# A change to a kernel

A Trainium2 kernel in Tile. Each change is traced through the code before it is run; then its result is given, and at the end why.

## The inputs

The reference program's inputs, by name, type and shape:

~~~text
L0_attn_x: float32 [2, 1024, 512]
L0_attn_Wq: float32 [512, 512]
L0_attn_bq: float32 [512]
L0_attn_Wkv: float32 [512, 128]
L0_attn_bkv: float32 [128]
L0_ffn_w1: float32 [1408, 512]
L0_ffn_w2: float32 [1408, 512]
L0_ffn_w3: float32 [512, 1408]
L1_attn_q_w: float32 [512, 512]
L1_attn_kv_w: float32 [256, 512]
L1_attn_c_w: float32 [512, 512]
L1_ffn_w_gate: float32 [512, 2048]
L1_ffn_w_up: float32 [512, 2048]
L1_ffn_w_down: float32 [2048, 512]
~~~

## The kernel

This version passes the check below. Parts that the changes do not touch are left out, as marked.

~~~python
import math
from contextlib import ExitStack
import concourse.bass as bass
import concourse.tile as tile
from concourse import mybir
from concourse.masks import make_causal_mask, make_identity
from concourse._compat import with_exitstack
F32 = mybir.dt.float32
BF16 = mybir.dt.bfloat16
F32R = mybir.dt.float32r
I32 = mybir.dt.int32
AF = mybir.ActivationFunctionType
ALU = mybir.AluOpType
AX = mybir.AxisListType
PSUM = bass.MemoryType.PSUM
P = 128
GT = 4
EPS_LN = 1e-5
@with_exitstack
def two_layer_sandwich(
    ctx: ExitStack,
    tc: tile.TileContext,
# ... lines 23 to 41 left out
):
    nc = tc.nc
    B, T, D = x.shape
    NT = B * T // P
    NG = NT // GT
    TB = T // P
    DC = D // P
    GW = GT * P
    H0 = f0_w1.shape[1]
    HC = H0 // P
    NS = f1_wd.shape[0]
    FF = NS * 4 * P
    xf = x.flatten_outer_dims().rearrange("(t p) d -> p t d", p=P)
    of = out.flatten_outer_dims().rearrange("(t p) d -> p t d", p=P)
    keep = ctx.enter_context(tc.tile_pool(name="keep", bufs=1))
    ps = ctx.enter_context(tc.tile_pool(name="ps", bufs=4, space=PSUM))
    n_o, n_ring = [0], [0]
    def ps_a(name):
        return ps.tile([P, 512], F32, tag="a", name=name)
    def ps_v(name):
        return ps.tile([P, 512], F32, tag="v", name=name, bufs=1)
    def ps_o(name):
        n_o[0] += 1
        if n_o[0] % 4 == 0:
            return ps_v(name)
        return ps.tile([P, 512], F32, tag="o", name=name, bufs=3)
    def ring(name, dtype=F32, shape=(P, 512)):
        n_ring[0] += 1
        if (n_ring[0] - 1) % 7 % 2:
            return ps.tile(list(shape), dtype, tag="o", name=name, bufs=3)
        return ps.tile(list(shape), dtype, tag="a", name=name)
    def ring8(name):
        n_ring[0] += 1
        k = (n_ring[0] - 1) % 8
        if k == 7:
            return ps_v(name)
        if k % 2:
            return ps.tile([P, 512], F32, tag="o", name=name, bufs=3)
        return ps_a(name)
    bank = [ps_a]
    ident = keep.tile([P, P], F32, tag="ident", name="ident")
    make_identity(nc, ident)
    ones = keep.tile([P, P], F32, tag="ones", name="ones")
    nc.gpsimd.memset(ones, 1.0)
    eps_t = keep.tile([P, 1], F32, tag="eps", name="eps_t")
    nc.gpsimd.memset(eps_t, EPS_LN)
    warm = keep.tile([P, 1], F32, tag="warm", name="warm")
    nc.scalar.activation(warm, eps_t, AF.Sqrt)
    x_sb = keep.tile([P, NT, D], F32, tag="x", name="x_sb")
    aw_stack, l0_stack, p0_stack = ExitStack(), ExitStack(), ExitStack()
    p0 = p0_stack.enter_context(tc.tile_pool(name="p0", bufs=1, side="right"))
    w0 = l0_stack.enter_context(tc.tile_pool(name="w0", bufs=1))
    s0 = l0_stack.enter_context(tc.tile_pool(name="s0", bufs=2))
    wq0 = p0.tile([P, DC, D], F32, tag="wq0", name="wq0")
    nc.scalar.dma_start(out=wq0, in_=a0_wq.rearrange("(c p) f -> p c f", p=P))
    wkv0 = p0.tile([P, DC, P], F32, tag="wkv0", name="wkv0")
    nc.scalar.dma_start(out=wkv0, in_=a0_wkv.rearrange("(c p) f -> p c f", p=P))
    w1 = w0.tile([P, DC, H0], F32R, tag="w1", name="w1")
    w2 = w0.tile([P, DC, H0], F32R, tag="w2", name="w2")
    w3 = w0.tile([P, HC, D], F32R, tag="w3", name="w3")
    def big(name, dtype):
        return s0.tile([P, DC * H0], dtype, tag="raw", name=name)
    def load_x(t0, t1):
        for t in range(t0, t1):
            nc.sync.dma_start(out=x_sb[:, t, :], in_=xf[:, t, :])
    def load_w(src, name):
        raw = big(f"raw_{name}", F32)
        s = src.rearrange("(c p) f -> p c f", p=P)
        n, f = s.shape[1:]
        for c in range(0, n, max(1, n // DC)):
            e = min(n, c + max(1, n // DC))
            nc.sync.dma_start(
                out=raw[:, c * f : e * f].rearrange("p (c f) -> p c f", f=f), in_=s[:, c:e, :]
            )
        return raw
    load_x(0, GT)
    bias = p0.tile([64, D + P], F32R, tag="bias", name="bias")
    ones_r = p0.tile([64, P], F32R, tag="ones_r", name="ones_r")
    braw = s0.tile([P, 2 * GW], F32, tag="hl", name="braw", bufs=4)[:64, : D + P]
    bhi = s0.tile([P, 2 * GW], F32R, tag="hl", name="bhi", bufs=4)[:64, : D + P]
# ... lines 122 to 133 left out
    def ln_stats(pool, srcs, name, roots=True):
        n = len(srcs)
        st = pool.tile([P, n, 6], F32, tag=f"st{n}", name=f"st_{name}")
        mv = pool.tile([P, n, 2], F32, tag=f"mv{n}", name=f"mv_{name}", bufs=4)
        rs = pool.tile([P, n], F32, tag=f"rs{n}", name=f"rs_{name}", bufs=4)
# ... lines 139 to 146 left out
    def inverse_root(pool, mv, n, name, rs=None):
        if rs is None:
            rs = pool.tile([P, n], F32, tag=f"rs{n}", name=f"rs_{name}", bufs=4)
        v = pool.tile([P, 2, n], F32, tag=f"nv{n}", name=f"nv_{name}", bufs=1)
        y = pool.tile([P, n], I32, tag=f"ny{n}", name=f"ny_{name}", bufs=1)
# ... lines 152 to 155 left out
        for _ in range(3):
# ... lines 157 to 160 left out
    def ln_apply(dst, src, mv, rs, k):
        nc.vector.tensor_scalar(
            dst, src, mv[:, k, 0:1], rs[:, k : k + 1], ALU.subtract, ALU.mult
        )
    def minus_mean(pool, mv, rs, n):
        nb = pool.tile([P, n], F32, tag=f"nb{n}", name=f"nb{n}", bufs=4)
        nc.vector.scalar_tensor_tensor(nb, mv[:, :, 0], -1.0, rs, ALU.mult, ALU.mult)
        return nb
    def transpose4(src, pt):
        for c in range(4):
            nc.tensor.transpose(pt[:, c * P : (c + 1) * P], src[:, c * P : (c + 1) * P], ident)
    def ln_residual(pool, src, t, name):
        mv, rs = ln_stats(pool, [src], name)
        tmp = pool.tile([P, D], F32, tag="tmp", name=f"tmp_{name}")
        ln_apply(tmp, src, mv, rs, 0)
        nc.gpsimd.tensor_tensor(x_sb[:, t, :], x_sb[:, t, :], tmp, ALU.add)
    NGRP, HPG, HD = 4, 8, 16
    NA = NGRP * HPG
    full = [P, NGRP, HPG, HD]
    ln0, scs, kvs = {}, {}, {}
    def l0_stats(g, ks=range(GT)):
        srcs = [x_sb[:, GT * g + k, :] for k in ks]
        mv, rs = ln_stats(s0, srcs, f"a0_{g}_{ks[0]}")
        for n, k in enumerate(ks):
            ln0[GT * g + k] = (mv, rs, n)
    xTs = {}
    def l0_pre(t):
        xn = s0.tile([P, D], F32, tag="xn", name=f"xna_{t}")
        ln_apply(xn, x_sb[:, t, :], *ln0.pop(t))
        pt = ps_o(f"pt_a0_{t}")
        transpose4(xn, pt)
        xTs[t] = p0.tile([P, DC, P], F32, tag="xT", name=f"xT_{t}", bufs=2)
        nc.scalar.copy(xTs[t].rearrange("p c t -> p (c t)"), pt)
    def l0_post(t):
# ... lines 195 to 200 left out
        kv = p0.tile([P, NGRP, 2, HD], F32, tag="kv", name=f"kv_{t}", bufs=NT - GT)
        nc.scalar.copy(kv.rearrange("p g s d -> p (g s d)"), pkv[:, :P])
        qk = p0.tile([P, NGRP, HPG, HD], F32, tag="qk", name=f"qk_{t}", bufs=2)
# ... lines 204 to 208 left out
        if k == 0:
            scs[g] = p0.tile([P, GT * NA, 1], F32, tag="sc", name=f"sc_{g}", bufs=NG)
# ... lines 211 to 215 left out
    def l0_softmax(g):
        sc = scs.pop(g)
        mx = p0.tile([P, GT * NA], F32, tag="mx", name=f"mx_{g}", bufs=1)
        nc.vector.tensor_reduce(mx, sc, AX.X, ALU.max)
        at = p0.tile([P, GT * NA, 1], F32, tag="at", name=f"at_{g}", bufs=1)
        nc.vector.tensor_tensor(at, sc, mx.unsqueeze(2), ALU.subtract)
        nc.scalar.activation(at, at, AF.Exp, scale=1.0 / math.sqrt(HD))
        sm = p0.tile([P, GT * NA], F32, tag="mx", name=f"sm_{g}", bufs=1)
        nc.vector.tensor_reduce(sm, at, AX.X, ALU.add)
        nc.vector.reciprocal(sm, sm)
        nc.vector.tensor_tensor(at, at, sm.unsqueeze(2), ALU.mult)
        return at
    def l0_values(g, at):
        x = Half()
        x.ao = []
        for k in range(GT):
            ao = p0.tile([P, D], F32, tag="ao", name=f"ao_{g}_{k}", bufs=GT)
# ... lines 233 to 242 left out
    def l0_add(g, x):
        for k in range(GT):
            ln_apply(x.ao[k], x.ao[k], x.mv, x.rs, k)
            xt = x_sb[:, GT * g + k, :]
            nc.gpsimd.tensor_tensor(xt, xt, x.ao[k], ALU.add)
    class Half:
        pass
    NQC = H0
    def junk_tile(name):
        return s0.tile([P, 2, GW], F32, tag="hl", name=name, bufs=4).rearrange("p s t -> p (s t)").bitcast(BF16)
    def quant_sums(raw, name):
        part = s0.tile([P, DC], F32, tag="part", name=f"part_{name}")
        for c in range(DC):
            nc.scalar.activation(
                junk_tile(f"abs_{name}_{c}")[:, :NQC], raw[:, c * NQC : (c + 1) * NQC], AF.Abs,
                accum_out=part[:, c : c + 1],
            )
        return part
    def quant_limits(part, name, pt):
        nc.tensor.matmul(pt[:, :DC], ones, part, start=True, stop=True)
        tot = s0.tile([P, 1], F32, tag="tot", name=f"tot_{name}")
        nc.vector.tensor_reduce(tot, pt[:, :DC], AX.X, ALU.add)
        th = s0.tile([P, 2], F32, tag="th", name=f"th_{name}", bufs=3)
        half = 0.5 / (P * DC * NQC)
        nc.vector.tensor_scalar(th[:, 0:1], tot, half, 0.5e-8, ALU.mult, ALU.add)
        nc.vector.tensor_scalar(th[:, 1:2], th[:, 0:1], -1.0, None, ALU.mult)
        return th
    def quant_apply(wt, raw, th, c):
        w = raw[:, c * NQC : (c + 1) * NQC]
        neg = junk_tile(f"neg_{c}")[:, :NQC]
        nc.vector.tensor_scalar(neg, w, th[:, 1:2], None, ALU.is_lt)
        nc.vector.scalar_tensor_tensor(
            wt.rearrange("p c f -> p (c f)")[:, c * NQC : (c + 1) * NQC],
            w, th[:, 0:1], neg, ALU.is_gt, ALU.subtract,
        )
    def l0_xT_stats(g):
        x = Half()
        x.g = g
        x.mv, x.rs = ln_stats(s0, [x_sb[:, GT * g + k, :] for k in range(GT)], f"f0_{g}")
        x.T = big(f"xTg_{g}", F32R)[:, : 2 * DC * GW].rearrange("p (s c t) -> p s c t", s=2, c=DC)
        x.n = {}
        return x
    def l0_xT_norm(x, k):
        x.n[k] = s0.tile([P, D], F32, tag="xn", name=f"xnf_{x.g}_{k}")
        ln_apply(x.n[k], x_sb[:, GT * x.g + k, :], x.mv, x.rs, k)
    def l0_xT(x, ks, pts):
        for k, pt in zip(ks, pts):
            transpose4(x.n.pop(k), pt)
        for k, pt in zip(ks, pts):
            src = pt.rearrange("p (c t) -> p c t", c=DC)
            cols = slice(k * P, (k + 1) * P)
            nc.scalar.copy(x.T[:, 0, :, cols], src)
            nc.vector.tensor_tensor(
                x.T[:, 1, :, cols], src, x.T[:, 0, :, cols].bitcast(F32), ALU.subtract
            )
    def l0_hidden(g, hc, xT):
# ... lines 299 to 307 left out
        h = s0.tile([P, GW], F32, tag="h", name=f"h0_{g}_{hc}")
        nc.scalar.activation(h, p1, AF.Sigmoid)
        nc.vector.tensor_tensor(h, h, p2, ALU.mult)
        hl = s0.tile([P, 2, GW], F32R, tag="hl", name=f"hl0_{g}_{hc}", bufs=4)
# ... lines 312 to 315 left out
    def l0_out(g, hc, hl):
# ... lines 317 to 324 left out
        if hc == HC - 1:
            po = pos0.pop(g)
            last = g == NG - 1
            pool = aw if last else s0
            mv, rs = ln_stats(pool, po, f"f0o_{g}")
            if last:
                nb = minus_mean(aw, mv, rs, GT)
            for k in range(GT):
                tmp = pool.tile([P, D], F32, tag="xn", name=f"tmp_{g}_{k}", bufs=2)
                if last and k % 2:
                    nc.scalar.activation(
                        tmp, po[k], AF.Identity, scale=rs[:, k : k + 1], bias=nb[:, k : k + 1]
                    )
                else:
                    ln_apply(tmp, po[k], mv, rs, k)
                xt = x_sb[:, GT * g + k, :]
                nc.gpsimd.tensor_tensor(xt, xt, tmp, ALU.add)
    NU = FF // (2 * P)
    HW = GW // 2
    dw = ctx.enter_context(tc.tile_pool(name="dw", bufs=2 * NU, space=bass.MemoryType.DRAM))
    kept, kept_down, pieces = {}, {}, []
    def left_piece(pool, tag, bufs, n, i):
        w = pool.tile([P, 8, 2, P], F32, tag=tag, name=f"wl_{n}_{i}", bufs=bufs)
        nc.sync.dma_start(
            out=w[:, 0:4].rearrange("p b c m -> p (b c m)"), in_=(f1_wg, f1_wu)[i][n]
        )
        kept[n, i] = dw.tile([P, 4, 2, P], F32, tag="kept", name=f"kept_{n}_{i}")
        a11, a12, a22, a21, s1_, s2_, s4_ = (w[:, k] for k in range(7))
        return kept[n, i], w, (
            (s1_, a21, a22, ALU.add), (s2_, s1_, a11, ALU.subtract),
            (a21, a11, a21, ALU.subtract), (s4_, a12, s2_, ALU.subtract),
        )
    def right_piece(pool, tag, bufs, S, j):
        w = pool.tile([P, 8, HW], F32, tag=tag, name=f"wr_{S}_{j}", bufs=bufs)
        nc.sync.dma_start(
            out=w[:, 0:4], in_=f1_wd[S].rearrange("p (b j d) -> p b j d", b=4, j=2)[:, :, j, :]
        )
        if j == 0:
            kept_down[S] = dw.tile([P, 4, 2, HW], F32, tag="keptd", name=f"keptd_{S}", bufs=NS)
        b11, b21, b22, b12, t1, t2, t4 = (w[:, k] for k in range(7))
        return kept_down[S][:, :, j, :], w, (
            (t1, b12, b11, ALU.subtract), (t2, b22, t1, ALU.subtract),
            (b12, b22, b12, ALU.subtract), (t4, b21, t2, ALU.subtract),
        )
# ... lines 369 to 371 left out
    def begin_piece(pool, tag, bufs):
        f, a, b = pieces.pop(0)
        begun.append(f(pool, tag, bufs, a, b))
    def end_piece(k=None):
        if begun:
            to, w, ops = begun[0]
            for op in ops if k is None else ops[k : k + 1]:
                nc.gpsimd.tensor_tensor(*op)
            if k is None or k == 3:
                nc.gpsimd.dma_start(out=to, in_=w[:, 3:7])
                begun.pop(0)
    NH, NKV, DK = 16, 4, 32
    REP = NH // NKV
    QK = D + NKV * DK
    NQ = T // GW
    dq = ctx.enter_context(
        tc.tile_pool(name="dq", bufs=B * NQ, space=bass.MemoryType.DRAM)
    )
    def transposed(src, pt, n=4):
        for c in range(n):
            nc.tensor.transpose(pt[:, c * P : (c + 1) * P], src[:, c * P : (c + 1) * P], ident)
# ... lines 393 to 396 left out
    def a1_start(b):
        st = Batch()
        st.b = b
        st.d, st.k, st.v = {}, {}, {}
        st.ln = {}
        st.oT = {}
        return st
    done = {}
    batches = {}
    def batch(b):
        if b not in batches:
            batches[b] = a1_start(b)
        return batches[b]
    def a1_stats(st, G):
        tiles = [x_sb[:, st.b * TB + G * GT + k, :] for k in range(GT)]
        mv, rs = ln_stats(aw, tiles, f"a1_{st.b}_{G}", roots=False)
        st.ln[G] = mv, rs, minus_mean(aw, mv, rs, GT)
    waiting_adds = []
    hold_adds = [False]
    def soon(f):
        if hold_adds[0]:
            waiting_adds.append(f)
        else:
            f()
    def flush():
        while waiting_adds:
            waiting_adds.pop(0)()
    def project_parts(st, i, on_act=False):
        nm = f"{st.b}_{i}"
        h = Task()
        G, ig = divmod(i, GT)
        cols = slice(ig * P, (ig + 1) * P)
        def first():
            if ig == 0:
                st.d[G] = dq.tile([2, P, NKV + 1, GW], F32, tag="dq", name=f"dq_{nm}")
                pool = aw if st.b == 0 else s1
                st.v[G] = pool.tile([P, GT, NKV * DK], F32, tag="v", name=f"v_{nm}", bufs=NQ)
                if G not in st.ln:
                    a1_stats(st, G)
            mv, rs, nb = st.ln[G]
            xn = aw.tile([P, D], F32, tag="xn", name=f"xn1_{nm}", bufs=2)
            if on_act:
# ... lines 439 to 441 left out
                )
            else:
                ln_apply(xn, x_sb[:, st.b * TB + i, :], mv, rs, ig)
            pt = bank[0](f"pxt_{nm}")
            transposed(xn, pt)
            h.xT = aw.tile([P, DC, P], F32, tag="xT", name=f"xT1_{nm}", bufs=2)
            nc.scalar.copy(h.xT.rearrange("p c t -> p (c t)"), pt)
        def second():
# ... lines 450 to 455 left out
            for c in range(DC):
# ... lines 457 to 459 left out
                )
            nc.scalar.copy(st.v[G][:, ig, :], pkv[:, NKV * DK : 2 * NKV * DK])
            h.ra = aw.tile([P, NH + NKV, DK], F32, tag="ra", name=f"ra_{nm}", bufs=2)
            rbs = [
                aw.tile([P, NKV, DK], F32, tag="rbk", name=f"rbk_{nm}"),
                aw.tile([P, D], F32, tag="xn", name=f"rbq_{nm}", bufs=2)
                .rearrange("p (h f) -> p h f", f=DK),
            ]
            for h0, n, ps_qk, ct, sit, rb_h in (
                (NH, NKV, pkv, cos_t, sin_t, rbs[0]), (0, NH, pq, cosq_t, sinq_t, rbs[1])
            ):
                src = ps_qk[:, : n * DK].rearrange("p (h f) -> p h f", f=DK)
# ... lines 472 to 482 left out
        def third():
# ... lines 484 to 488 left out
            hi, lo = [
                aw.tile([P, NKV + 1, P], F32R, tag=f"hl{n}", name=f"hl{n}_{nm}") for n in range(2)
            ]
            for pt, c0, c1 in ((pk, NKV, NKV + 1), (pq, 0, NKV)):
                src = pt[:, : (c1 - c0) * P].rearrange("p (c t) -> p c t", t=P)
                nc.scalar.copy(hi[:, c0:c1, :], src)
# ... lines 495 to 500 left out
    with tc.manual_schedule(engines={mybir.EngineType.PE, mybir.EngineType.Pool}):
# ... lines 502 to 527 left out
        l0_pre(7)
        at = l0_softmax(0)
        l0_post(6)
        l0_pre(8)
        ao = l0_values(0, at)
        l0_post(7)
        l0_pre(9)
        l0_add(0, ao)
        l0_post(8)
        l0_pre(10)
        l0_stats(3)
        l0_post(9)
        l0_pre(11)
        quant_apply(w2, raw2, th2, 0)
        l0_post(10)
        xs = l0_xT_stats(0)
        l0_pre(12)
        quant_apply(w2, raw2, th2, 1)
        l0_post(11)
        l0_pre(13)
        quant_apply(w2, raw2, th2, 2)
        l0_post(12)
        l0_pre(14)
        quant_apply(w2, raw2, th2, 3)
        part3 = quant_sums(raw3, "w3")
        l0_post(13)
        l0_pre(15)
        l0_xT_norm(xs, 0)
        l0_xT_norm(xs, 1)
        l0_post(14)
        l0_xT(xs, (0, 1), [ps_o(f"pt_f0_{k}") for k in (0, 1)])
        l0_xT_norm(xs, 2)
        l0_xT_norm(xs, 3)
        th3 = quant_limits(part3, "w3", ps_o("psum_w3"))
        l0_post(15)
        l0_xT(xs, (2, 3), [ps_o(f"pt_f0_{k}") for k in (2, 3)])
        pend = []
        def outs(n):
            for _ in range(n):
                l0_out(*pend.pop(0))
        for g in range(NG):
            nxt = None
            for hc in range(HC):
                pend.append((g, hc, l0_hidden(g, hc, xs.T)))
                if g == 0 and hc == 0:
                    for c in range(DC):
                        quant_apply(w3, raw3, th3, c)
                if g == NG - 1 and hc == HC - 1:
                    parts[GT][1]()
                    parts[GT + 1][0]()
                    parts[GT + 1][1]()
                    parts[GT + 2][0]()
                if hc == HC - 1:
                    outs(2)
                elif hc != 2 and (g > 0 or hc > 2):
                    outs(1)
                if g + 1 < NG:
                    if hc == 2:
                        at = l0_softmax(g + 1)
                        ao = l0_values(g + 1, at)
                    if hc == 3:
                        l0_add(g + 1, ao)
                    if hc == 4:
                        nxt = l0_xT_stats(g + 1)
                    if hc in (6, 7):
                        for k in (0, 1):
                            l0_xT_norm(nxt, 2 * (hc - 6) + k)
                    if hc in (7, 8):
                        ks = (2 * (hc - 7), 2 * (hc - 7) + 1)
                        l0_xT(nxt, ks, [ps_a(f"pt_f{g + 1}_{k}") for k in ks])
                else:
                    if hc == 0:
                        for G in range(NQ):
                            a1_stats(batch(0), G)
                        parts = [project_parts(batch(0), i, on_act=i > GT + 1) for i in range(TB)]
                    if 1 <= hc <= 2 * GT:
                        if hc % 2:
                            parts[hc // 2][0]()
                            if hc > 1:
                                parts[hc // 2 - 1][2]()
                        else:
                            parts[hc // 2 - 1][1]()
                    elif hc == 2 * GT + 1:
                        parts[GT - 1][2]()
                        done[0] = GT
                        parts[GT][0]()
                step = HC * g + hc
                if step <= HC * (NG - 2) + 3:
                    if step % 3 == 2:
                        end_piece()
                    elif step % 3 == 0 and step < HC * (NG - 2) + 2:
                        begin_piece(p0, "wq0", 1)
                if g == NG - 2 and hc == 4:
                    p0_stack.close()
                    aw = aw_stack.enter_context(tc.tile_pool(name="aw", bufs=1, side="right"))
                    wq1 = aw.tile([P, DC, D], F32, tag="wq1", name="wq1")
                    wkv1 = aw.tile([P, DC, 256], F32, tag="wkv1", name="wkv1")
                    nc.sync.dma_start(out=wq1, in_=a1_wq.rearrange("(c p) f -> p c f", p=P))
                    nc.sync.dma_start(out=wkv1, in_=a1_wkv.rearrange("(c p) f -> p c f", p=P))
                    cos_t = aw.tile([P, TB, 32], F32, tag="cos", name="cos_t")
                    sin_t = aw.tile([P, TB, 32], F32, tag="sin", name="sin_t")
                    nc.sync.dma_start(out=cos_t, in_=rope_cos.rearrange("(t p) f -> p t f", p=P))
                    nc.sync.dma_start(out=sin_t, in_=rope_sin.rearrange("(t p) f -> p t f", p=P))
                    cosq_t = aw.tile([P, TB, 32], F32, tag="cosq", name="cosq_t")
                    sinq_t = aw.tile([P, TB, 32], F32, tag="sinq", name="sinq_t")
                    nc.sync.dma_start(out=cosq_t, in_=ropeq_cos.rearrange("(t p) f -> p t f", p=P))
                    nc.sync.dma_start(out=sinq_t, in_=ropeq_sin.rearrange("(t p) f -> p t f", p=P))
            xs = nxt
        outs(len(pend))
    l0_stack.close()
    at_stack = ExitStack()
    wc_pool = at_stack.enter_context(tc.tile_pool(name="wc", bufs=1))
    s1 = at_stack.enter_context(tc.tile_pool(name="s1", bufs=2))
    wc1 = wc_pool.tile([P, DC, D], F32, tag="wc1", name="wc1")
    nc.sync.dma_start(out=wc1, in_=a1_wc.rearrange("(c p) f -> p c f", p=P))
    identb = wc_pool.tile([P, P], BF16, tag="identb", name="identb")
    nc.vector.tensor_copy(identb, ident)
    cmaskb = wc_pool.tile([P, P], BF16, tag="cmaskb", name="cmaskb")
    cmask = s1.tile([P, D], F32, tag="xn", name="cmask", bufs=1)[:, :P]
    make_causal_mask(nc, cmask, mask_val=-3.0e38)
    nc.vector.tensor_copy(cmaskb, cmask)
    onesb = wc_pool.tile([P, P], BF16, tag="onesb", name="onesb")
    nc.gpsimd.memset(onesb, 1.0)
    pms = []
    for k in range(2):
        pm = wc_pool.tile([P, GT, REP, DK], BF16, tag=f"pm{k}", name=f"pm{k}")
        nc.gpsimd.memset(pm, 0.0)
        pms.append(pm)
    n_pm = 0
    def in_pieces(m, name):
        nonlocal n_pm
        pm = pms[n_pm % 2]
        n_pm += 1
        r1 = s1.tile([P, GT, REP], F32, tag="r1", name=f"r1_{name}")
        nc.vector.tensor_copy(pm[:, :, :, 0], m)
        nc.vector.tensor_tensor(r1, m, pm[:, :, :, 0], ALU.subtract)
        nc.vector.tensor_copy(pm[:, :, :, 1], r1)
        nc.vector.tensor_tensor(pm[:, :, :, 2], r1, pm[:, :, :, 1], ALU.subtract)
        return pm
    def pieces_T(pm, name):
        pt = ring(f"pmt_{name}", BF16, (P, GT, P))
        for ii in range(GT):
            nc.tensor.transpose(pt[:, ii, :], pm[:, ii, :, :].rearrange("p r f -> p (r f)"), identb)
        mT = s1.tile([P, GW], BF16, tag="mT", name=f"mT_{name}")
        nc.scalar.copy(mT, pt.rearrange("p i t -> p (i t)"))
        return mT
    def load_q(tk):
        tk.q = s1.tile([P, REP, GW], F32, tag="q4", name=f"q4_{tk.nm}", bufs=4)
        src = tk.st.d[tk.Q][:, :, tk.g, :].rearrange("s (r d) t -> s d r t", r=REP)
        for blk in range(4):
            nc.sync.dma_start(out=tk.q[blk * DK : (blk + 1) * DK], in_=src[blk % 2])
    def load_k(st, G):
        st.k[G] = s1.tile([P, NKV, GW], F32, tag="k4", name=f"k4_{st.b}_{G}", bufs=3)
        src = st.d[G][:, :, NKV, :].rearrange("s (g d) t -> s d g t", g=NKV)
        for blk in range(4):
            nc.sync.dma_start(out=st.k[G][blk * DK : (blk + 1) * DK], in_=src[blk // 2])
    def score_step(tk, ii, ch, heads):
        st, g, i = tk.st, tk.g, GT * tk.Q + ii
        k0 = ch * GW
        k1 = min(k0 + GW, (i + 1) * P)
        w = k1 - k0
        for r in heads:
            pa = ring(f"psc_{tk.nm}_{ii}_{ch}_{r}")
            nc.tensor.matmul(
                pa[:, :w], tk.q.bitcast(F32R)[:, r, ii * P : (ii + 1) * P],
                st.k[ch].bitcast(F32R)[:, g, :w],
                start=True, stop=True,
            )
            if k1 == (i + 1) * P:
                nc.tensor.matmul(
                    pa[:, w - P : w], identb, cmaskb, start=False, stop=True,
                    skip_group_check=True,
                )
            mx = tk.mx[:, ii, r, ch : ch + 1]
            nc.vector.tensor_reduce(mx, pa[:, :w], AX.X, ALU.max, negate=True)
            junk = s1.tile(
                [P, GW], BF16, tag="junk", name=f"junk_{tk.nm}_{ii}_{ch}_{r}", bufs=3
            )
            nc.scalar.activation(
                junk[:, :w], pa[:, :w], AF.Exp, bias=mx, accum_out=tk.sm[:, ii, r, ch : ch + 1]
            )
    LN2, R2 = math.log(2.0), math.sqrt(2.0)
    def minus_log(v, m, name):
        def tmp(tag, dtype=F32):
            return s1.tile([P, GT, REP], dtype, tag=tag, name=f"{tag}_{name}", bufs=1)
        vi = v.bitcast(I32)
        e, f = tmp("lge", I32), tmp("lgf", I32)
        ef, z, z2, p = tmp("lgw"), tmp("lgz"), tmp("lgy"), tmp("lgp")
        nc.vector.tensor_scalar(e, vi, 23, None, ALU.logical_shift_right)
        nc.vector.tensor_scalar(
            f, vi, 0x7FFFFF, 0x3F800000, ALU.bitwise_and, ALU.bitwise_or
        )
        fr = f.bitcast(F32)
        nc.vector.tensor_scalar(ef, e, -LN2, 126.5 * LN2, ALU.mult, ALU.add)
        nc.vector.tensor_scalar(z, fr, R2, None, ALU.add)
        nc.vector.reciprocal(z, z)
        nc.vector.scalar_tensor_tensor(z, fr, R2, z, ALU.subtract, ALU.mult)
        nc.vector.tensor_tensor(z2, z, z, ALU.mult)
        nc.vector.tensor_scalar(p, z2, 1.0 / 9.0, 1.0 / 7.0, ALU.mult, ALU.add)
        nc.vector.tensor_tensor(p, p, z2, ALU.mult)
        nc.vector.scalar_tensor_tensor(p, p, 1.0 / 5.0, z2, ALU.add, ALU.mult)
        nc.vector.scalar_tensor_tensor(p, p, 1.0 / 3.0, z2, ALU.add, ALU.mult)
        nc.vector.scalar_tensor_tensor(p, p, 1.0, z, ALU.add, ALU.mult)
        nc.vector.scalar_tensor_tensor(ef, p, -2.0, ef, ALU.mult, ALU.add)
        nc.vector.tensor_tensor(ef, ef, m, ALU.add)
        return ef
    def shifts(tk):
        m, sm = tk.mx[:, :, :, 0], tk.sm[:, :, :, 0]
        if tk.Q > 0:
            n = tk.Q + 1
            m = s1.tile([P, GT, REP], F32, tag="mfin", name=f"mfin_{tk.nm}")
            nc.vector.tensor_reduce(m, tk.mx[:, :, :, :n], AX.X, ALU.min)
            d = s1.tile([P, GT, REP, n], F32, tag="md", name=f"md_{tk.nm}")
            nc.vector.tensor_tensor(
                d, m.unsqueeze(3).to_broadcast([P, GT, REP, n]), tk.mx[:, :, :, :n], ALU.subtract
            )
            nc.scalar.activation(d, d, AF.Exp)
            nc.vector.tensor_tensor(d, d, tk.sm[:, :, :, :n], ALU.mult)
            sm = s1.tile([P, GT, REP], F32, tag="sfin", name=f"sfin_{tk.nm}")
            nc.vector.tensor_reduce(sm, d, AX.X, ALU.add)
        tk.pm = in_pieces(minus_log(sm, m, tk.nm), tk.nm)
    def maxima_T(tk):
        tk.mT = pieces_T(tk.pm, tk.nm)
    def prob_step(tk, j):
        st, g = tk.st, tk.g
        jj = j - GT * tk.Q
        c0 = max(jj, 0) * P
        pas = [ring(f"pst_{tk.nm}_{j}_{r}") for r in range(REP)]
        for r in range(REP):
            nc.tensor.matmul(
                pas[r][:, c0:],
                st.k[j // GT].bitcast(F32R)[:, g, (j % GT) * P : (j % GT + 1) * P],
                tk.q.bitcast(F32R)[:, r, c0:], start=True, stop=False,
            )
        for r in range(REP):
            rows = slice(DK * r, DK * r + DK)
            nc.tensor.matmul(
                pas[r][:, c0:], onesb[rows, :], tk.mT[rows, c0:], start=False, stop=True
            )
        for pr in range(2):
            p = s1.tile([P, 2, GW], F32, tag="pT", name=f"pT_{tk.nm}_{j}_{pr}", bufs=4)
            for e in range(2):
                nc.scalar.activation(p[:, e, c0:], pas[2 * pr + e][:, c0:], AF.Exp)
            if jj >= 0:
                nc.gpsimd.affine_select(
                    out=p[:, :, c0 : c0 + P], in_=p[:, :, c0 : c0 + P],
                    compare_op=ALU.is_ge, fill=0.0, base=0,
                    pattern=[[0, 2], [1, P]], channel_multiplier=-1,
                )
            tk.pT[j, pr] = p
    def value_step(tk, j):
        st, g = tk.st, tk.g
        c0 = max(j - GT * tk.Q, 0) * P
        last = GT * tk.Q + GT - 1
        if j == 0:
            tk.po = ps_v(f"po_{tk.nm}")
        for r in range(REP):
            nc.tensor.matmul(
                tk.po[DK * r : DK * r + DK, c0:], st.v[j // GT][:, j % GT, g * DK : (g + 1) * DK],
                tk.pT[j, r // 2][:, r % 2, c0:], start=(j == 0), stop=(j == last),
            )
        del tk.pT[j, 0], tk.pT[j, 1]
        if j == last:
            if g == 0:
                st.oT[tk.Q] = s1.tile([P, NKV, GW], F32, tag="oT", name=f"oT_{tk.nm}", bufs=1)
            nc.vector.tensor_copy(st.oT[tk.Q][:, g, :], tk.po)
    def output_parts(st, Q):
        def part(ii):
            nm = f"{st.b}_{Q}_{ii}"
            py = ring(f"py_{nm}")
            for c in range(DC):
                nc.tensor.matmul(
                    py, st.oT[Q][:, c, ii * P : (ii + 1) * P], wc1[:, c, :],
                    start=(c == 0), stop=(c == DC - 1),
                )
            mv, rs = ln_stats(s1, [py], f"y_{nm}", roots=False)
            xt = x_sb[:, st.b * TB + GT * Q + ii, :]
            tmp = s1.tile([P, D], F32, tag="xn", name=f"tmpy_{nm}", bufs=1)
            ln_apply(tmp, py, mv, rs, 0)
            soon(lambda: nc.gpsimd.tensor_tensor(xt, xt, tmp, ALU.add))
        return [lambda ii=ii: part(ii) for ii in range(GT)]
    tw = aw_stack.enter_context(tc.tile_pool(name="tw", bufs=1, side="right"))
    tasks = []
    for b in range(B):
        for Q in range(NQ):
            for g in range(NKV):
                tk = Task()
                tk.b, tk.Q, tk.g, tk.n, tk.nm = b, Q, g, len(tasks), f"{b}_{Q}_{g}"
                tk.pT = {}
                tasks.append(tk)
    due = {}
    def later(step, parts, apart=1):
        for k, f in enumerate(parts):
            due.setdefault(step + k * apart, []).append(f)
    w1a = None
    derived = {}
    def load_unit(n):
        derived[n] = []
        for i, src in enumerate((f1_wg, f1_wu)):
            pool = w1b if n % 3 == 2 else w1a
            w = pool.tile(
                [P, 7, 2, P], F32, tag="w7", name=f"w7_{n}_{i}", bufs=2 if n % 3 == 2 else 4
            )
            nc.sync.dma_start(
                out=w[:, 0:3].rearrange("p b c m -> p (b c m)"), in_=src[n % NU][:, : 6 * P]
            )
            nc.sync.dma_start(out=w[:, 3:7], in_=kept[n % NU, i])
            derived[n].append([w[:, k] for k in range(7)])
    def sides(xT, xd):
        b11, b12 = xT[:, 0:2, :HW], xT[:, 0:2, HW:]
        b21, b22 = xT[:, 2:4, :HW], xT[:, 2:4, HW:]
        nc.vector.tensor_tensor(xd[:, 0], b12, b11, ALU.subtract)
        nc.vector.tensor_tensor(xd[:, 1], b22, xd[:, 0], ALU.subtract)
        nc.vector.tensor_tensor(b12, b22, b12, ALU.subtract)
        nc.vector.tensor_tensor(xd[:, 2], b21, xd[:, 1], ALU.subtract)
        return (b11, b21, b22, xd[:, 0], xd[:, 1], b12, xd[:, 2])
    loaded = [0]
    def finish(b, i):
        done[b] = i + 1
    def load_upto(n):
        while loaded[0] < min(n, len(tasks)):
            tk = tasks[loaded[0]]
            tk.st = batch(tk.b)
            if done.get(tk.b, 0) < GT * (tk.Q + 1):
                return
            if tk.g == 0:
                load_k(tk.st, tk.Q)
            load_q(tk)
            loaded[0] += 1
    with tc.manual_schedule(engines={mybir.EngineType.PE, mybir.EngineType.Pool}):
        s_steps = [
            (tk, ii, ch)
            for tk in tasks for ii in range(GT) for ch in range(tk.Q + 1)
        ]
        t_steps = [(tk, j) for tk in tasks for j in range(GT * tk.Q + GT)]
        first, s_end, n = {}, {}, 0
        for tk in tasks:
            first[tk.n] = n
            n += GT * (tk.Q + 1)
            s_end[tk.n] = n
        pos = 0
        def scores_up_to(n, step, between=lambda: None):
            nonlocal pos
            while pos < min(n, len(s_steps)):
                tk, ii, ch = s_steps[pos]
                if ii == 0 and ch == 0:
                    load_upto(tk.n + 2)
                    assert loaded[0] > tk.n
                    tk.mx = s1.tile([P, GT, REP, NQ], F32, tag="mxs", name=f"mxs_{tk.nm}", bufs=3)
                    tk.sm = s1.tile([P, GT, REP, NQ], F32, tag="sms", name=f"sms_{tk.nm}", bufs=3)
                score_step(tk, ii, ch, range(0, 2))
                between()
                score_step(tk, ii, ch, range(2, REP))
                pos += 1
                if pos == s_end[tk.n]:
                    shifts(tk)
                    later(first[tk.n] - 1, [lambda tk=tk: maxima_T(tk)])
        RATE = 4.0 / 3.0
        def wanted(step):
            return max(
                math.ceil(
                    s_end[tk.n]
                    - RATE * max(0, first[tk.n] - min(5, 3 + tk.n // 2) - step)
                )
                for tk in tasks
            )
        load_upto(2)
        parts[GT][2]()
        finish(0, GT)
        parts[GT + 2][1]()
        parts[GT + 1][2]()
        finish(0, GT + 1)
        bank[0] = ring
        parts[GT + 3][0]()
        scores_up_to(1, -2)
        parts[GT + 3][1]()
        parts[GT + 2][2]()
        finish(0, GT + 2)
        scores_up_to(2, -2)
        parts[GT + 3][2]()
        finish(0, GT + 3)
        scores_up_to(s_end[0], -2)
        scores_up_to(wanted(-1), -1)
        for f in due.pop(-1):
            f()
        n1 = first[NQ * NKV]
        begins = [(1, i, 1+2*i) for i in range(TB)]
        for b, i, at in begins:
            hold = []
            def begin(b=b, i=i, hold=hold):
                hold.extend(project_parts(batch(b), i))
                hold[0]()
            def end(b=b, i=i, hold=hold):
                hold[2]()
                finish(b, i)
            later(at, [begin, lambda hold=hold: hold[1](), flush, end])
        for k in range(len(pieces)):
            later(2 + 4 * k, [lambda: begin_piece(tw, "w8", 2)])
            for i in range(4):
                later(4 + 4 * k + i, [lambda i=i: end_piece(i)])
        assert 4 * len(pieces) + 8 <= len(t_steps) - 3 * GT * NQ
        f1_first = Task()
        def f1_begin():
            nonlocal w1a
            aw_stack.close()
            w1a = ctx.enter_context(tc.tile_pool(name="w1a", bufs=1, side="right"))
            load_unit(0)
            load_unit(1)
            f1_first.xT = w1a.tile([P, DC, GW], F32, tag="xT", name="xTg1_0")
            f1_first.xd = w1a.tile([P, 3, 2, HW], F32, tag="xd", name="xdg1_0")
            f1_first.mv, f1_first.rs = ln_stats(s1, [x_sb[:, k, :] for k in range(GT)], "f1_0", roots=False)
        def f1_tile(k):
            xn = s1.tile([P, D], F32, tag="xn", name=f"xnf1_{k}", bufs=1)
            ln_apply(xn, x_sb[:, k, :], f1_first.mv, f1_first.rs, k)
            pt = ring(f"ptf1_{k}")
            transposed(xn, pt)
            nc.scalar.copy(
                f1_first.xT[:, :, k * P : (k + 1) * P],
                pt.rearrange("p (c t) -> p c t", c=DC),
            )
            if k == GT - 1:
                f1_first.B = sides(f1_first.xT, f1_first.xd)
        later(len(t_steps) - 3 * GT * NQ, [f1_begin])
        for k in range(GT):
            later(len(t_steps) - GT * NQ + k, [lambda k=k: f1_tile(k)])
        prev = []
        def values(step):
            if len(prev) < 2 and step < len(t_steps):
                return
            ptk, pj = prev.pop(0)
            value_step(ptk, pj)
            if pj == GT * ptk.Q + GT - 1 and ptk.g == NKV - 1:
                later(step + 1, output_parts(ptk.st, ptk.Q))
        for step, (tk, j) in enumerate(t_steps):
            hold_adds[0] = True
            prob_step(tk, j)
            flush()
            prev.append((tk, j))
            waiting = [lambda: values(step)]
            def between():
                while waiting:
                    waiting.pop()()
            scores_up_to(wanted(step), step, between)
            between()
            for f in due.pop(step, []):
                f()
        values(len(t_steps))
        while due:
            step = min(due)
            flush()
            for f in due.pop(step):
                f()
        flush()
    at_stack.close()
    w1b = ctx.enter_context(tc.tile_pool(name="w1b", bufs=1))
    s2 = ctx.enter_context(tc.tile_pool(name="s2", bufs=2))
    down = {}
    def load_down(g, S):
        w = w1b.tile([P, 7, 2, HW], F32, tag="wd7", name=f"wd7_{g}_{S}", bufs=2)
        nc.sync.dma_start(
            out=w[:, 0:3].rearrange("p b j d -> p (b j d)"), in_=f1_wd[S][:, : 3 * D]
        )
        nc.sync.dma_start(out=w[:, 3:7], in_=kept_down[S])
        down[g, S] = [w[:, k] for k in range(7)]
    chain, slots = [], [0]
    last = [None]
    def fill(items, n=6):
        chain.extend(items)
        slots[0] = n
    def choose(all=False):
        share = sum(w for w, _ in chain) / max(1, slots[0])
        slots[0] -= 1
        while chain and (all or share > 0.2):
            w, f = chain.pop(0)
            f()
            share -= w
    def product(p, a, b, first=False):
        for c in range(2):
            nc.tensor.matmul(
                p, a[:, c, :], b[:, c, :], start=(first and c == 0), stop=(c == 1),
                skip_group_check=not first,
            )
    def add(d, p):
        nc.vector.tensor_tensor(d, d, p, ALU.add)
    def f1_unit(u, nm, B, w, h, ab, then):
        b11, b21, b22, t1, t2, t3, t4 = B
        gate = w1a.tile([P, 2, GW], F32, tag="gate", name=f"gate_{nm}", bufs=2)
        p5 = w1a.tile([P, 2, HW], F32, tag="p5", name=f"p5_{nm}", bufs=1)
        hu = h.rearrange("p (i u) t -> p u i t", u=2)[:, u]
        au = ab.rearrange("p (i u) t -> p u i t", u=2)[:, u]
        dst = (gate, hu)
        prior = last[0]
        banks = {
            n: [ring8(f"p{n}1_{nm}_{i}")[:, :HW] for i in "gu"]
            for n in ("acb" if prior else "bca")
        }
        pa, pb, pc = banks["a"], banks["b"], banks["c"]
        for i in range(2):
            product(pb[i], w[i][0], b11, first=True)
            nc.scalar.copy(dst[i][:, 0, :HW], pb[i])
            product(pc[i], w[i][4], t1, first=True)
            nc.scalar.copy(p5[:, i, :], pc[i])
            if i == 0 and prior:
                prior.sigmoid()
        if prior:
            prior.multiply()
        choose()
        for i in range(2):
            product(pb[i], w[i][5], t2)
            nc.scalar.copy(dst[i][:, 0, HW:], pb[i])
            product(pa[i], w[i][1], b21, first=True)
            add(dst[i][:, 0, :HW], pa[i])
        if prior:
            prior.size()
        choose()
        for i in range(2):
            product(pb[i], w[i][3], t3)
            nc.scalar.copy(dst[i][:, 1, HW:], pb[i])
            product(pc[i], w[i][6], b22)
            add(dst[i][:, 0, HW:], pc[i])
            add(dst[i][:, 1, HW:], p5[:, i, :])
        choose()
        for i in range(2):
            product(pb[i], w[i][2], t4)
            nc.scalar.copy(dst[i][:, 1, :HW], pb[i])
        me = last[0] = Task()
        me.sigmoid = lambda: nc.scalar.activation(au, gate, AF.Sigmoid)
        def multiply():
            nc.vector.tensor_tensor(gate, gate, au, ALU.mult)
            nc.vector.tensor_tensor(hu, hu, gate, ALU.mult)
        def size():
            nc.scalar.activation(au, hu, AF.Abs)
            if u == 1:
                fill(then(choice(nm, h, ab)))
        me.multiply, me.size = multiply, size
    def f1_hidden(g, S, B, then):
        pool = w1a if S == 0 else s2
        h = pool.tile([P, 4, GW], F32, tag=f"h{S}", name=f"h1_{g}_{S}", bufs=1)
        ab = s2.tile([P, 4, GW], F32, tag="ab", name=f"ab_{g}_{S}", bufs=1)
        for u in range(2):
            n = NU * g + 2 * S + u
            if n + 2 < NU * NG:
                load_unit(n + 2)
            if S < 2 and u == 1:
                load_down(g, S)
            f1_unit(u, f"{g}_{S}_{u}", B, derived.pop(n), h, ab, then)
        return h
    def choice(nm, h, ab):
        ops = []
        def op2(us, *a):
            ops.append((us, lambda: nc.vector.tensor_tensor(*a)))
        g1 = s2.tile([P, 3, GW], BF16, tag="g1", name=f"g1_{nm}", bufs=1)
        g2 = s2.tile([P, 2, GW], BF16, tag="g2", name=f"g2_{nm}", bufs=1)
        g3 = s2.tile([P, GW], BF16, tag="g3", name=f"g3_{nm}", bufs=1)
        op2(1.8, g1, ab[:, 0:3, :], ab[:, 1:4, :], ALU.is_ge)
        op2(1.2, g2, ab[:, 0:2, :], ab[:, 2:4, :], ALU.is_ge)
        op2(0.7, g3, ab[:, 0, :], ab[:, 3, :], ALU.is_ge)
        sa = s2.tile([P, 2, GW], BF16, tag="sa", name=f"sa_{nm}", bufs=1)
        sb = s2.tile([P, 2, GW], BF16, tag="sb", name=f"sb_{nm}", bufs=1)
        op2(0.7, sa, g1[:, 0:2, :], g2, ALU.add)
        op2(0.7, sb, g1[:, 1:3, :], g2, ALU.add)
        op2(0.4, sa[:, 0, :], sa[:, 0, :], g3, ALU.add)
        op2(0.4, sa[:, 1, :], sa[:, 1, :], g1[:, 0, :], ALU.subtract)
        op2(0.4, sb[:, 0, :], g1[:, 2, :], sb[:, 0, :], ALU.subtract)
        op2(0.4, sb[:, 1, :], sb[:, 1, :], g3, ALU.add)
        for j, (s, lim, op) in enumerate((
            (sa[:, 0, :], 2.0, ALU.is_ge), (sa[:, 1, :], 1.0, ALU.is_ge),
            (sb[:, 0, :], 0.0, ALU.is_ge), (sb[:, 1, :], 1.0, ALU.is_le),
        )):
            ops.append((0.7, lambda j=j, s=s, lim=lim, op=op: nc.vector.scalar_tensor_tensor(
                h[:, j, :], s, lim, h[:, j, :], op, ALU.mult
            )))
        return ops
    sums = {}
    def token_sums(g, S, h):
        x = s2.tile([P, 3, 2, HW], F32, tag="hx", name=f"hx_{g}_{S}")
        a11, a12 = h[:, 0:2, :HW], h[:, 2:4, :HW]
        a21, a22 = h[:, 0:2, HW:], h[:, 2:4, HW:]
        sums[S] = (a11, a12, a22, a21, x[:, 0], x[:, 1], x[:, 2])
        return [
            (0.7, lambda a=a: nc.vector.tensor_tensor(*a)) for a in (
                (x[:, 0], a21, a22, ALU.add), (x[:, 1], x[:, 0], a11, ALU.subtract),
                (a21, a11, a21, ALU.subtract), (x[:, 2], a12, x[:, 1], ALU.subtract),
            )
        ]
    def run(items):
        for _, f in items:
            f()
    def f1_down(g, S, k, acc):
        a11, a12, a22, s3_, s1_, s2_, s4_ = sums[S]
        b11, b21, b22, t3, t1, t2, t4 = down[g, S]
        pairs = ((a11, b11), (s1_, t1), (a12, b21), (s2_, t2), (s4_, b22), (s3_, t3), (a22, t4))
        for m, (a, b) in enumerate(pairs):
            for j in range(2):
                start = S == 0 and j == 0 and m % 2 == 0
                nc.tensor.matmul(
                    acc[m // 2][:, m % 2 * HW : (m % 2 + 1) * HW],
                    a[:, j, k * P : (k + 1) * P], b[:, j, :],
                    start=start, stop=True, skip_group_check=not start,
                )
    def f1_collect(nm, acc):
        o = s2.tile([P, 2, GW], F32, tag="xo", name=f"o_{nm}")
        p15 = s2.tile([P, 2, HW], F32, tag="p15", name=f"p15_{nm}", bufs=1)
        e = s2.tile([P, 2, HW], F32, tag="e", name=f"e_{nm}", bufs=1)
        two = [P, 2, HW]
        def halves(t):
            return t.rearrange("p (i d) -> p i d", i=2)
# ... lines 1135 to 1144 left out
        def last_part():
            nc.vector.tensor_tensor(o[:, 1, :HW], acc[3][:, :HW], e[:, 1, :], ALU.add)
        return o, last_part
    def norm_items(srcs, nm, use):
        n = len(srcs)
        st = s2.tile([P, n, 6], F32, tag=f"st{n}", name=f"st_{nm}")
        mv = s2.tile([P, n, 2], F32, tag=f"mv{n}", name=f"mv_{nm}", bufs=4)
        def one(k):
            nc.vector.bn_stats(out=st[:, k, :], in_=srcs[k])
            nc.vector.bn_aggr(out=mv[:, k, :], in_=st[:, k, :])
        return [(0.9, lambda k=k: one(k)) for k in range(n)] + [
            (2.8, lambda: use(mv, inverse_root(s2, mv, n, nm)))
        ]
    def f1_store(g, k, collected, late, final):
        o, finish_o = collected
        def add_x(i, mv, rs):
            t = GT * g + k + 2 * i
            ln_apply(o[:, i, :], o[:, i, :], mv, rs, i)
            nc.gpsimd.tensor_tensor(x_sb[:, t, :], x_sb[:, t, :], o[:, i, :], ALU.add)
            nc.gpsimd.dma_start(out=of[:, t, :], in_=x_sb[:, t, :])
        def use(mv, rs):
            for i in range(2):
                add_x(i, mv, rs)
        if final:
            for i in range(2):
                t = GT * g + k + 2 * i
                mv, rs = ln_stats(s2, [o[:, i, :]], f"f1_{g}_{k}_{i}")
                if i == 0:
# ... lines 1173 to 1177 left out
                    eng, queue = nc.gpsimd, nc.gpsimd
                else:
                    ln_apply(o[:, 1, :], o[:, 1, :], mv, rs, 0)
                    eng, queue = nc.vector, nc.sync
# ... lines 1182 to 1188 left out
        elif g == NG - 1:
            use(*ln_stats(s2, [o[:, i, :] for i in range(2)], f"f1_{g}_{k}"))
        else:
            run(items)
    def f1_norm(g):
        tiles = [x_sb[:, GT * g + k, :] for k in range(GT)]
        pairs = [
            s2.tile([P, 2, D], F32, tag="xo", name=f"xnf1_{g}_{k}") for k in range(GT // 2)
# ... lines 1197 to 1199 left out
        def use(mv, rs):
            got.extend((rs, minus_mean(s2, mv, rs, GT)))
        def scale(k):
            rs, nb = got
            nc.scalar.activation(
                xns[k], tiles[k], AF.Identity, scale=rs[:, k : k + 1], bias=nb[:, k : k + 1]
            )
# ... lines 1207 to 1209 left out
    def f1_xT(g, xns):
        xT = w1a.tile([P, DC, GW], F32, tag="xT", name=f"xTg1_{g}")
        xd = w1a.tile([P, 3, 2, HW], F32, tag="xd", name=f"xdg1_{g}")
        for k in range(GT):
            pt = ring8(f"ptf1_{g}_{k}")
            transpose4(xns[k], pt)
            nc.scalar.copy(
                xT[:, :, k * P : (k + 1) * P], pt.rearrange("p (c t) -> p c t", c=DC)
            )
        return xT, xd
    B = f1_first.B
    E = mybir.EngineType
    with tc.manual_schedule(engines={E.PE, E.Activation, E.DVE, E.SP, E.Pool}):
        for g in range(NG):
# ... lines 1224 to 1226 left out
                def then(ops, S=S):
                    if S == 0:
                        return ops + token_sums(g, 0, hs[0])
                    if S == 1 and more:
                        return ops + norm
                    if S == 2 and more:
                        for k in range(GT):
                            ops.insert(3 * k + 3, scales[k])
                    return ops
# ... lines 1236 to 1247 left out
            if more:
                B = sides(xT, xd)
# ... lines 1250 to 1265 left out
):
# ... lines 1267 to 1269 left out
    def lay(a):
        return np.ascontiguousarray(a)
    def hidden_columns(w):
        w = np.asarray(w)
        d, f = w.shape
        return lay(w.reshape(d, f // 512, 128, 4).transpose(0, 1, 3, 2).reshape(d, f))
    def units(w):
        v = hidden_columns(w).reshape(2, 2, 128, 4, 2, 2, 128)
        v = v.transpose(3, 5, 2, 4, 0, 1, 6)
        b = [v[:, :, :, i, k] for i, k in ((0, 0), (0, 1), (1, 1), (1, 0))]
        return lay(np.stack(b, axis=3).reshape(8, 128, 1024))
    def down(w):
        v = np.asarray(w).reshape(4, 128, 2, 2, 2, 256)
        b = [v[:, :, i, :, k] for i, k in ((0, 0), (1, 0), (1, 1), (0, 1))]
        return lay(np.stack(b, axis=2).reshape(4, 128, 2048))
# ... lines 1285 to 1312 left out
    for name, a in ins.items():
        arrays[f"in_{name}"] = a
        args.append(
            nc.dram_tensor(f"in_{name}", a.shape, mybir.dt.from_np(a.dtype), kind="ExternalInput").ap()
        )
    shape = tuple(np.shape(L0_attn_x))
    args.append(nc.dram_tensor("out", shape, F32, kind="ExternalOutput").ap())
# ... lines 1320 to 1324 left out
~~~

## The check

Each version is built for the chip and then run in the instruction-level simulator with its race detector on. The run must end, and the outputs must be finite and agree with the reference within bounds. A version can fail by a data race, a semaphore race, a deadlock, NaN or inf, wrong values, a read of memory that it has not written, or a refusal by the build. The simulator fills memory that was never written with NaN and refuses most reads of bytes that still belong to an earlier tile. Tile gives a tile its slot at its first write; tiles of one tag take their slots in the order in which the code first writes them, while other ready work may be reordered; a deadlock over slots is found when the kernel is built.

## Change 1, to the kernel above

~~~diff
--- before.py
+++ after.py
@@ -677,7 +677,7 @@
         for blk in range(4):
             nc.sync.dma_start(out=tk.q[blk * DK : (blk + 1) * DK], in_=src[blk % 2])
     def load_k(st, G):
-        st.k[G] = s1.tile([P, NKV, GW], F32, tag="k4", name=f"k4_{st.b}_{G}", bufs=3)
+        st.k[G] = s1.tile([P, NKV, GW], F32, tag="k4", name=f"k4_{st.b}_{G}", bufs=4)
         src = st.d[G][:, :, NKV, :].rearrange("s (g d) t -> s d g t", g=NKV)
         for blk in range(4):
             nc.sync.dma_start(out=st.k[G][blk * DK : (blk + 1) * DK], in_=src[blk // 2])
@@ -809,7 +809,7 @@
     tw = aw_stack.enter_context(tc.tile_pool(name="tw", bufs=1, side="right"))
     tasks = []
     for b in range(B):
-        for Q in range(NQ):
+        for Q in range(NQ) if b == 0 else reversed(range(NQ)):
             for g in range(NKV):
                 tk = Task()
                 tk.b, tk.Q, tk.g, tk.n, tk.nm = b, Q, g, len(tasks), f"{b}_{Q}_{g}"
@@ -850,8 +850,9 @@
             tk.st = batch(tk.b)
             if done.get(tk.b, 0) < GT * (tk.Q + 1):
                 return
-            if tk.g == 0:
-                load_k(tk.st, tk.Q)
+            for G in range(tk.Q + 1):
+                if G not in tk.st.k:
+                    load_k(tk.st, G)
             load_q(tk)
             loaded[0] += 1
     with tc.manual_schedule(engines={mybir.EngineType.PE, mybir.EngineType.Pool}):
@@ -957,7 +958,7 @@
             ptk, pj = prev.pop(0)
             value_step(ptk, pj)
             if pj == GT * ptk.Q + GT - 1 and ptk.g == NKV - 1:
-                later(step + 1, output_parts(ptk.st, ptk.Q))
+                later(step + 1, output_parts(ptk.st, ptk.Q), 2)
         for step, (tk, j) in enumerate(t_steps):
             hold_adds[0] = True
             prob_step(tk, j)
~~~

### Trace

1. The hunks, in order.
- `load_k`: tag "k4" in `s1` goes from 3 to 4 slots of [P, NKV, GW] F32.
- Task loop: batch 1 takes Q in reversed order, which alters `tasks`, `s_steps`, `t_steps`, `first` and `s_end`.
- `load_upto`: loads every missing G up to `tk.Q` instead of only G = Q at g == 0.
- `values`: the output parts are spaced 2 steps apart. They read `st.oT` (tag "oT", bufs=1).

2. Sizes. `l0_pre(15)` and `parts[GT + 3]` give NT = 16 and TB = 8. With GT = 4 and GW = 512, NG = 4, T = 1024, NQ = 2 and B = 2. There are 16 tasks. A Q0 task has 4 t-steps and a Q1 task has 8, so `t_steps` has 96. The new order is: batch 0 Q0 at 0–15, batch 0 Q1 at 16–47, batch 1 Q1 at 48–79, batch 1 Q0 at 80–95.

3. K slots. There are four K tiles in all, (0,0), (0,1), (1,0) and (1,1), for four slots, so none is reused. Each is 4·512·4 = 8192 bytes per partition. Growth is 8192 bytes.

Does that fit while `w1a` coexists with `s1`?
- `s1`: q4 32768, k4 32768, pT 16384, oT 8192, v 4096, junk 3072, mT 2048, xn 2048, and about 2600 for r1, mxs, sms, the logs, md, and the statistics, whose code is partly left out. About 103976.
- `wc`: 8192 + 768 + 2048 = 11008.
- `keep`: 32768 + 1024 + small, about 33856.
- `w1a`: w7 28672, xT 8192, xd 6144, gate 8192, p5 2048, h0 8192 = 61440.

The sum is about 210280, against 208 KiB = 212992, the usable figure that the Trainium skill's SBUF page gives. The printed tiles fit by under 3 KiB; left-out lines keep this from being exact.

4. Does `load_upto` load K before its first read? Task 0 loads G 0. Task 4 (batch 0, Q1) finds G 0 present and loads G 1. Task 8 (batch 1, Q1) loads G 0 and G 1, and `score_step` for ch 0 and 1 reads both. Task 12 finds G 0 present. `st.k` is written under the same keys that `score_step` and `prob_step` read. Closed by `if G not in tk.st.k`.

5. Is batch 1 projected in time? Task 8 now needs `done[1] >= 8`. `begins` has `1+2*i`, so i = 7 starts at 15 and `end` runs at 18. Task 8 is asked for when task 7's scores begin. `wanted` passes 40 through 48 − 4/3·(35 − step) > 40, hence step 30. The assertion `loaded[0] > tk.n` holds, and `st.v[0]`, `st.v[1]` of batch 1 sit in two `s1` slots.

6. Does closing `aw_stack` at 96 − 24 = 72 still precede no batch 0 use? Batch 0's last value step is index 47, run at step 48, and batch 1's `v` is in `s1`. Closed by `pool = aw if st.b == 0 else s1`.

7. Output spacing. `values` returns while `len(prev) < 2`, so index n runs at step n + 1.
- Batch 0 Q0: last index 15 runs at 16; parts at 17, 19, 21, 23. The next `oT` is written after index 23, at step 24. In order.
- Batch 0 Q1: index 47 at 48; parts at 49, 51, 53, 55. Next `oT` at step 56. In order.
- Batch 1 Q1: index 79 at 80; parts at 81, 83, 85, 87. The next task is Q0 g 0 with t-steps 80–83, so its last value step, index 83, runs at step 84.

So the first write of the new `oT`, `nc.vector.tensor_copy(st.oT[Q][:, g, :], tk.po)`, is traced before parts 2 and 3 of the old tile.

8. Is that only a wait? The single slot frees after the old tile's last reader, the matmuls of part 3 at step 87. DVE is not in this `manual_schedule`, so its copy could be delayed until then. PE is in it, so PE follows code order.

At step 85 `values` runs inside `between`, ahead of `due.pop`. It handles index 84: g 1, j == 0, `tk.po = ps_v(...)`, tag "v" with bufs=1. The previous `po` in that slot is released only after the copy at step 84 has read it.

The chain: PE's step 85 value matmul waits for the "v" slot; the slot waits for the copy; the copy waits for the "oT" slot; that waits for PE matmuls of part 2 (later in step 85) and part 3 (step 87), which stand behind the value matmul on PE. The cycle closes.

9. Does spacing 1 matter here? It would put the parts at 81–84, and the last would precede step 85's value matmul on PE. So the new spacing together with the reversed order closes the cycle.

10. The final group's parts start at step 97, drained by `while due`; no later `oT` exists there.

11. Weighing. Loading, gating and batch 1's V hold. Space is tight but the printed tiles fit. The slot cycle among "oT", "v" and PE order is certain on any schedule that keeps PE in code order, and it is found while the kernel is built. The forecast is a deadlock.

Verdict before the run: it deadlocks (chance of passing: 4 in 100).

### Result

The version deadlocked.

~~~text
DeadlockException: Deadlock detected!
Tile oT_1_0_0_8743 (needed by I-8744, InstTensorCopy from kernel.py::793) is waiting for a slot of tag 'oT' of pool 's1' (bufs=1); all of that tag's slots are held by oT_1_1_0_7202.
Tile po_1_0_1_8779 (needed by I-8780, InstMatmult from kernel.py::785) is waiting for a slot of tag 'v' of pool 'ps' (bufs=1); all of that tag's slots are held by po_1_0_0_8494.
If the tiles on a line above must be live at the same time, raise bufs= for their tag or give some of them another tag.
  line 1321, in kernel: with tile.TileContext(nc) as tc:
~~~

## Trying a fix

Steps 7 to 9 found it: oT_1_0_0 waits behind oT_1_1_0, and po_1_0_1 behind po_1_0_0. The spacing 2 is too wide only before batch 1's Q0. A second oT slot needs 8192 bytes, against step 3's estimated margin under 3 KiB.

~~~diff
--- before.py
+++ after.py
@@ -959,5 +959,5 @@
             value_step(ptk, pj)
             if pj == GT * ptk.Q + GT - 1 and ptk.g == NKV - 1:
-                later(step + 1, output_parts(ptk.st, ptk.Q), 2)
+                later(step + 1, output_parts(ptk.st, ptk.Q), 2 if ptk.b == 0 else 1)
         for step, (tk, j) in enumerate(t_steps):
             hold_adds[0] = True
~~~

Batch 1's Q1 parts now fall at 81 to 84. The oT copy, traced at 84, waits for part 3 at 84, before the value matmul at 85 on PE. The kernel above has the same pattern at step 52. Batch 0 keeps spacing 2, with 8-step tasks behind it. Slot counts and bytes stay. The remaining risk is SBUF space, where 8192 added bytes leave an estimated margin under 3 KiB with some lines left out. Chance of passing: 84 in 100.

The patched version passed the check.

The run confirms that parts at steps 81 to 84 end the slot cycle, and that the SBUF growth builds. The patch cures the fault for the check; it was not run on a chip. It gives up the wider spacing in batch 1, of which only the Q1 group, followed by four-step tasks, needs that. The choice goes by `ptk.b`, not by the next group's length. The space doubt rested partly on left-out lines.

## Why change 1 failed

The rule, from the message and the code: a `bufs=1` slot passes on only after the old tile's last reader, and PE runs in code order because it is named in `manual_schedule`. Before the change, spacing 1 protected these lines at the one Q1-to-Q0 boundary: parts at 49 to 52, copy at 52, next "v" matmul at 53.

On a chip. The build stops while the instructions are being ordered, so no program exists and nothing reaches a chip.

The trace in hindsight. The forecast was right, and steps 7 and 8 decided it. Step 9 is true of this version, but its "together with the reversed order closes the cycle" must not be read as if the reversed order were needed: spacing alone suffices. In the original order batch 0 Q1 is followed by batch 1 Q0, so spacing 2 would put parts at 49, 51, 53 and 55, two of them behind the matmul of step 53 (recounted, not run). Step 3's doubt rested partly on left-out lines. The patched version keeps four "k4" slots, the reversed order and the new loading, which settles the doubts of steps 3 to 6 for this check.

To carry over. When the emission of a tile's last readers is moved later, recount the shortest gap to the next first write that needs its slot, and see whether an in-order engine meets an instruction waiting on that write, directly or through another slot, before the remaining readers.
